# A change to a kernel

A Trainium2 kernel in Tile for eight cores. Each change is traced through the code before it is run; then its result is given, and at the end why.

## The inputs

From the reference program:

~~~python
kernel_name = 'mk_recurrent_d1_jaxref_r4_f74a61'
~~~

The reference program's inputs, by name, type and shape, before any split over the cores:

~~~text
L0_attn_x: bfloat16 [16, 512, 256]
L0_attn_W_down: bfloat16 [256, 128]
L0_attn_b_down: bfloat16 [128]
L0_attn_W_in: bfloat16 [128, 512]
L0_attn_conv_w: bfloat16 [256, 4]
L0_attn_conv_b: bfloat16 [256]
L0_attn_W_x: bfloat16 [256, 64]
L0_attn_W_dt: bfloat16 [32, 256]
L0_attn_b_dt: bfloat16 [256]
L0_attn_A_log: bfloat16 [256, 16]
L0_attn_D_skip: bfloat16 [256]
L0_attn_W_out: bfloat16 [256, 128]
L0_attn_ln_g: bfloat16 [128]
L0_attn_ln_b: bfloat16 [128]
L0_attn_W_up: bfloat16 [128, 256]
L0_attn_b_up: bfloat16 [256]
L0_ffn_gate: bfloat16 [256, 8]
L0_ffn_W1: bfloat16 [8, 256, 512]
L0_ffn_b1: bfloat16 [8, 512]
L0_ffn_W2: bfloat16 [8, 512, 256]
L0_ffn_b2: bfloat16 [8, 256]
~~~

## The kernel

This version passes the check below.

~~~python
from contextlib import ExitStack
from concourse import mybir, bass
from concourse.masks import make_identity
AF = mybir.ActivationFunctionType
Op = mybir.AluOpType
AX = mybir.AxisListType
BF = mybir.dt.bfloat16
F32 = mybir.dt.float32
ET = mybir.EngineType
D = 256
BD = 128
NST = 16
E = 8
H = 512
L = 512
NB = 2
T = NB * L
SEGS = ((0, 0, 512, 4, 512, 0), (1, 0, 384, 4, 384, 0), (1, 384, 128, 16, 130, 2))
UNITS = [(si, ng, d) for si, (_, _, _, gn, _, _) in enumerate(SEGS) for ng in range(NST // gn) for d in range(2)]
NU = len(UNITS)
ESET = "natural_log_exp_and_others"
def input_shard_spec():
    return {"L0_attn_x": (("core_a", "core_b", "hbm"), None, None)}
def kernel(tc, ins, outs):
    nc = tc.nc
    v, s, g, pe, sy = nc.vector, nc.scalar, nc.gpsimd, nc.tensor, nc.sync
    ins = {k: a[tuple(slice(None) for _ in a.shape)] for k, a in ins.items()}
    out = outs[0][:, :, :]
    P = "L0_attn_"
    xbc_d = nc.dram_tensor("xbc_d", (NB, 32, L), BF)
    gt_d = nc.dram_tensor("gt_d", (NB, E, L), BF)
    with ExitStack() as es:
        cp = es.enter_context(tc.sbuf_pool(name="const", bufs=1))
        wk = es.enter_context(tc.sbuf_pool(name="work", bufs=2))
        pp = es.enter_context(tc.psum_pool(name="ps", bufs=1))
        es.enter_context(tc.manual_schedule(engines={ET.PE, ET.Activation, ET.DVE, ET.Pool, ET.SP}))
        def mm(dtype=F32, shape=(128, 512)):
            return pp.tile(list(shape), dtype, name="mm", tag="mm", bufs=4)
        def dep(a, b):
            tc.add_manual_dep(a.ins, b.ins.name, mybir.DependencyInfo(mybir.DependencyClass.Sync, mybir.DependencyReason.DATA), reason="order")
        x_sb = cp.tile([128, 8, D], BF, name="x_sb")
        xsrc = ins[P + "x"].rearrange("b (j p) d -> p (b j) d", p=128)
        w_in = cp.tile([128, 512], BF, name="w_in")
        gate = cp.tile([128, 2, E], BF, name="gate")
        convw = wk.tile([128, 256, 4], BF, name="convw", tag="yz", bufs=1)
        w_down = cp.tile([128, 2, BD], BF, name="w_down")
        vec = cp.tile([128, 11], BF, name="vec")
        w_x = cp.tile([128, 2, 64], BF, name="w_x")
        w_dt = cp.tile([32, 256], BF, name="w_dt")
        alog = cp.tile([128, 2, NST], BF, name="alog")
        w1 = [cp.tile([128, 2, H], BF, name=f"w1_{e}") for e in range(E)]
        w2 = [cp.tile([128, 4, D], BF, name=f"w2_{e}") for e in range(E)]
        b1r = cp.tile([128, E, 128], BF, name="b1r")
        b2r = cp.tile([8, D], BF, name="b2r")
        w_out = cp.tile([128, 2, BD], BF, name="w_out")
        w_up = cp.tile([128, D], BF, name="w_up")
        w1s = ins["L0_ffn_W1"].rearrange("e (k p) h -> p e k h", p=128)
        w2s = ins["L0_ffn_W2"].rearrange("e (k p) d -> p e k d", p=128)
        def ld(o, i):
            sy.dma_start(out=o, in_=i)
        def load_expert(e):
            ld(w1[e][:], w1s[:, e])
            ld(w2[e][:], w2s[:, e])
        es.enter_context(nc.allow_non_contiguous_dma(reason="per-partition vectors"))
        for h in range(4):
            (sy if h % 2 == 0 else s).dma_start(out=x_sb[:, 2 * h:2 * h + 2, :], in_=xsrc[:, 2 * h:2 * h + 2, :])
        s.dma_start(out=w_in[:], in_=ins[P + "W_in"])
        s.dma_start(out=gate[:], in_=ins["L0_ffn_gate"].rearrange("(k p) e -> p k e", p=128))
        ld(w_down[:], ins[P + "W_down"].rearrange("(k p) m -> p k m", p=128))
        ld(vec[:, 0:1], ins[P + "b_down"].unsqueeze(1))
        ld(convw[:].rearrange("p d k -> p (d k)"), ins[P + "conv_w"].flatten().unsqueeze(0).to_broadcast([128, 1024]))
        ld(vec[:, 1:3], ins[P + "conv_b"].rearrange("(k p) -> p k", p=128))
        ld(w_x[:], ins[P + "W_x"].rearrange("(k p) m -> p k m", p=128))
        ld(w_dt[:], ins[P + "W_dt"])
        ld(vec[:, 3:5], ins[P + "b_dt"].rearrange("(k p) -> p k", p=128))
        ld(alog[:], ins[P + "A_log"].rearrange("(k p) n -> p k n", p=128))
        ld(vec[:, 5:7], ins[P + "D_skip"].rearrange("(k p) -> p k", p=128))
        b1v = ins["L0_ffn_b1"].rearrange("e (m h) -> m e h", m=4)
        for r in range(4):
            ld(b1r[32 * r:32 * r + 1], b1v[r:r + 1])
        ld(b2r[:], ins["L0_ffn_b2"])
        load_expert(0)
        load_expert(1)
        ld(vec[:, 7:8], ins[P + "ln_g"].unsqueeze(1))
        ld(vec[:, 8:9], ins[P + "ln_b"].unsqueeze(1))
        ld(vec[:, 9:11], ins[P + "b_up"].rearrange("(k p) -> p k", p=128))
        ld(w_out[:], ins[P + "W_out"].rearrange("(k p) m -> p k m", p=128))
        ld(w_up[:], ins[P + "W_up"])
        ident = cp.tile([128, 128], BF, name="ident")
        make_identity(nc, ident[:])
        ones = cp.tile([128, 512], BF, name="ones")
        eps = cp.tile([128, 1], F32, name="eps")
        mhalf = cp.tile([128, 4], F32, name="mhalf")
        hp = cp.tile([128, NB, 4 + L], BF, name="hp")
        inv128 = cp.tile([128, 128], BF, name="inv128")
        dA = [cp.tile([128, 2080], F32, name=f"dA{i}") for i in range(3)]
        junk = cp.tile([128, 1], F32, name="junk")
        v.memset(eps[:], 1e-5)
        v.memset(ones[:], 1.0)
        v.memset(mhalf[:], -0.5)
        v.memset(hp[:, :, 0:4], 0.0)
        v.memset(inv128[:], 1.0 / BD)
        for t in dA:
            v.memset(t[:, 0:2048].rearrange("p (n t) -> p n t", n=4)[:, :, 0:1], 0.0)
        s.activation(junk[:], eps[:], AF.Sqrt)
        def warm(n):
            w = mm()
            for _ in range(n):
                pe.matmul(w[:], lhsT=ones[:, 0:128], rhs=ones[:], start=True, stop=True)
        st = cp.tile([128, 8, 6], F32, name="st")
        mv = cp.tile([128, 8, 2], F32, name="mv")
        rstd = cp.tile([128, 8], F32, name="rstd")
        sd = cp.tile([128, 8], F32, name="sd")
        xn = wk.tile([128, 8, D], BF, name="xn", tag="hc", bufs=2)
        xnT = cp.tile([128, 2, T], BF, name="xnT")
        xT = wk.tile([128, 2, T], BF, name="xT", tag="hs", bufs=2)
        vecf = cp.tile([128, 11], F32, name="vecf")
        wk4 = cp.tile([128, 4, 256], BF, name="wk4")
        def transposes(src, j2):
            pt = mm(BF, (128, 2, 2, 128))
            for jj in range(2):
                for k in range(2):
                    pe.transpose(pt[:, k, jj, :], src[:, 2 * j2 + jj, 128 * k:128 * k + 128], ident[:])
            return pt
        def evac(eng, dst, j2, pt):
            o, i = dst[:, :, 256 * j2:256 * j2 + 256], pt[:].rearrange("p k j t -> p k (j t)")
            if eng is s:
                s.copy(o, i)
            else:
                v.tensor_copy(out=o, in_=i)
        def stats(*js):
            for j in js:
                v.bn_stats(out=st[:, j, :], in_=x_sb[:, j, :])
        def aggr(b):
            for j in range(4 * b, 4 * b + 4):
                v.bn_aggr(out=mv[:, j, :], in_=st[:, j, :])
        def norm(*js):
            for j in js:
                v.tensor_scalar(out=xn[:, j, :], in0=x_sb[:, j, :], scalar1=mv[:, j, 0:1], scalar2=rstd[:, j:j + 1],
                                op0=Op.subtract, op1=Op.mult)
        xc = cp.tile([128, 2, NB, L], BF, name="xc")
        zs = cp.tile([128, 2, NB, L], BF, name="zs")
        dt = cp.tile([128, 2, NB, L], BF, name="dt")
        dtx = cp.tile([128, 2, NB, L], BF, name="dtx")
        xd = cp.tile([64, NB, L], BF, name="xd")
        def down(b, eng):
            ph = mm()
            for k in range(2):
                pe.matmul(ph[:], lhsT=w_down[:, k, :], rhs=xnT[:, k, L * b:L * b + L], start=(k == 0), stop=(k == 1))
            if eng is s:
                s.activation(hp[:, b, 4:4 + L], ph[:], AF.Identity, bias=vecf[:, 0:1])
            else:
                v.tensor_scalar(out=hp[:, b, 4:4 + L], in0=ph[:], scalar1=vecf[:, 0:1], scalar2=None, op0=Op.add)
        def conv(b, d):
            pc = mm()
            for k in range(4):
                pe.matmul(pc[:], lhsT=wk4[:, k, 128 * d:128 * d + 128], rhs=hp[:, b, 1 + k:1 + k + L], start=(k == 0), stop=(k == 3))
            s.activation(xc[:, d, b, :], pc[:], AF.Silu, bias=vecf[:, 1 + d:2 + d])
        def zproj(b, d):
            pz = mm()
            pe.matmul(pz[:], lhsT=w_in[:, 256 + 128 * d:384 + 128 * d], rhs=hp[:, b, 4:4 + L], start=True, stop=True)
            s.activation(zs[:, d, b, :], pz[:], AF.Silu)
        def xproj(b):
            px = mm(F32, (64, 512))
            for d in range(2):
                pe.matmul(px[:], lhsT=w_x[:, d, :], rhs=xc[:, d, b, :], start=(d == 0), stop=(d == 1))
            v.tensor_copy(out=xd[:, b, :], in_=px[:])
            ld(xbc_d[b], xd[32:64, b, :])
        def dtproj(b):
            for d in range(2):
                pd = mm()
                pe.matmul(pd[:], lhsT=w_dt[:, 128 * d:128 * d + 128], rhs=xd[0:32, b, :], start=True, stop=True)
                s.activation(dt[:, d, b, :], pd[:], AF.Softplus, bias=vecf[:, 3 + d:4 + d])
        def dtxmul(b, d):
            v.tensor_tensor(out=dtx[:, d, b, :], in0=dt[:, d, b, :], in1=xc[:, d, b, :], op=Op.mult)
        cs = cp.tile([128, E], F32, name="cs")
        lgt = cp.tile([128, 8, E], F32, name="lgt")
        t8 = cp.tile([128, 8, E], F32, name="t8")
        u8 = cp.tile([128, 8, E], F32, name="u8")
        mx = cp.tile([128, 8, 8], F32, name="mx")
        sm = cp.tile([128, 8], F32, name="sm")
        gb = cp.tile([128, NB, 4, E], BF, name="gb")
        gbc = [cp.tile([128, E, L], BF, name=f"gbc{b}") for b in range(NB)]
        gT = cp.tile([8, NB, L], BF, name="gT")
        sel8 = cp.tile([8, 2, 128], BF, name="sel8")
        B8 = [128, 8, E]
        def logits(lg_ps, js):
            for j in js:
                for k in range(2):
                    pe.matmul(lg_ps[:, j, :], lhsT=xT[:, k, 128 * j:128 * j + 128], rhs=gate[:, k, :], start=(k == 0), stop=(k == 1))
        def gate1(lg_ps):
            v.tensor_copy(out=cs[:], in_=lg_ps[:, 8, :])
            v.tensor_tensor(out=t8[:], in0=mv[:, :, 0:1].to_broadcast(B8), in1=cs[:].unsqueeze(1).to_broadcast(B8), op=Op.mult)
            v.tensor_tensor(out=lgt[:], in0=lg_ps[:, 0:8, :], in1=t8[:], op=Op.subtract)
            v.tensor_tensor(out=lgt[:], in0=lgt[:], in1=rstd[:].unsqueeze(2).to_broadcast(B8), op=Op.mult)
            for j in range(8):
                v.max(out=mx[:, j, :], in_=lgt[:, j, :])
            v.tensor_tensor(out=t8[:], in0=lgt[:], in1=mx[:, :, 0:1].to_broadcast(B8), op=Op.subtract)
            v.tensor_tensor(out=lgt[:], in0=lgt[:], in1=mx[:, :, 1:2].to_broadcast(B8), op=Op.is_ge)
        def gate_tanh():
            s.activation(t8[:], t8[:], AF.Tanh, scale=0.5)
        def gate2():
            v.tensor_scalar(out=u8[:], in0=t8[:], scalar1=-1.0, scalar2=1.0, op0=Op.mult, op1=Op.add)
            v.reciprocal(out=u8[:], in_=u8[:])
            v.scalar_tensor_tensor(out=t8[:].rearrange("p a b -> p (a b)"), in0=t8[:].rearrange("p a b -> p (a b)"), scalar=1.0,
                                   in1=u8[:].rearrange("p a b -> p (a b)"), op0=Op.add, op1=Op.mult)
            v.reduce_sum(out=sm[:], in_=t8[:], axis=AX.X)
            v.reciprocal(out=sm[:], in_=sm[:])
            v.tensor_tensor(out=t8[:], in0=t8[:], in1=lgt[:], op=Op.mult)
            v.tensor_tensor(out=t8[:], in0=t8[:], in1=sm[:].unsqueeze(2).to_broadcast(B8), op=Op.mult)
            v.reduce_sum(out=sm[:], in_=t8[:], axis=AX.X)
            v.tensor_scalar(out=sm[:], in0=sm[:], scalar1=1e-12, scalar2=None, op0=Op.max)
            v.reciprocal(out=sm[:], in_=sm[:])
            v.tensor_tensor(out=gb[:].rearrange("p b j e -> p (b j) e"), in0=t8[:], in1=sm[:].unsqueeze(2).to_broadcast(B8), op=Op.mult)
        def gate3():
            gt_ps = mm(BF, (8, NB, L))
            for b in range(NB):
                for j in range(4):
                    pe.transpose(gt_ps[:, b, 128 * j:128 * j + 128], gb[:, b, j, :], ident[:])
            v.tensor_copy(out=gT[:], in_=gt_ps[:])
            ld(gt_d[:, :, :].rearrange("b e t -> e b t"), gT[:])
        def gate_pe(e):
            pg = mm()
            pe.matmul(pg[:], lhsT=sel8[:, e, :], rhs=gT[:, 0, :], start=True, stop=True)
            v.tensor_copy(out=gbc[0][:, e, :], in_=pg[:])
        def gate_bc(b, e0, e1):
            ld(gbc[b][:, e0:e1], gt_d[b, e0:e1].unsqueeze(0).to_broadcast([128, e1 - e0, L]))
        Am = cp.tile([128, 2, NST], F32, name="Am")
        diagD = cp.tile([128, 2, 128], BF, name="diagD")
        carry = cp.tile([128, 2, NST], BF, name="carry")
        ypsum = {}
        bcs = {}
        bxs = {}
        hts = {}
        hcs = {}
        def geo(u):
            si, ng, d = UNITS[u]
            b, t0, n, gn, w, pad = SEGS[si]
            return si, ng, d, b, t0, n, gn, w, pad
        def view(t, u):
            _, _, _, _, _, n, gn, w, pad = geo(u)
            return t[:, 0:gn * w].rearrange("p (n t) -> p n t", n=gn)
        def bcload(si, ng, which, i0=0, i1=None):
            b, t0, n, gn, w, pad = SEGS[si]
            i1 = i1 or gn
            key = (si, ng, which)
            if key not in bcs:
                bcs[key] = wk.tile([128, 2048], BF, name="bt" if which == 0 else "ct")
            o = bcs[key][:, 0:gn * n].rearrange("p (n t) -> p n t", n=gn)[:, i0:i1]
            n0 = 16 * which + ng * gn
            ld(o, xbc_d[b, n0 + i0:n0 + i1, t0:t0 + n].unsqueeze(0).to_broadcast([128, i1 - i0, n]))
        def bcview(si, ng, which):
            b, t0, n, gn, w, pad = SEGS[si]
            return bcs[(si, ng, which)][:, 0:gn * n].rearrange("p (n t) -> p n t", n=gn)
        def dazero(u):
            _, _, _, _, _, n, gn, w, pad = geo(u)
            v.memset(view(dA[u % 3], u)[:, :, 0:max(pad, 1)], 0.0)
        def exps(u, i0=0, i1=None):
            si, ng, d, b, t0, n, gn, w, pad = geo(u)
            o = view(dA[u % 3], u)
            c0 = 0 if pad else 1
            for i in range(i0, i1 or gn):
                s.activation(o[:, i, pad + c0:pad + n], dt[:, d, b, t0 + c0:t0 + n], AF.Exp, scale=Am[:, d, ng * gn + i:ng * gn + i + 1])
        def bmul(u, eng, i0=0, i1=None):
            si, ng, d, b, t0, n, gn, w, pad = geo(u)
            i1 = i1 or gn
            if i0 == 0:
                bxs[u] = wk.tile([128, 2080], BF, name="bx", bufs=3)
            eng.tensor_tensor(out=view(bxs[u], u)[:, i0:i1, pad:pad + n],
                              in0=dtx[:, d, b, t0:t0 + n].unsqueeze(1).to_broadcast([128, i1 - i0, n]),
                              in1=bcview(si, ng, 0)[:, i0:i1], op=Op.mult)
        def scan(u, i0=0, i1=None):
            si, ng, d, b, t0, n, gn, w, pad = geo(u)
            i1 = i1 or gn
            if i0 == 0:
                hts[u] = wk.tile([128, 2080], BF, name="ht")
                if pad:
                    v.tensor_copy(out=view(bxs[u], u)[:, :, 0:pad], in_=carry[:, d, :].unsqueeze(2).to_broadcast([128, NST, pad]))
            f = lambda t: t[:, i0 * w:i1 * w]
            v.tensor_tensor_scan(out=f(hts[u]), data0=f(dA[u % 3]), data1=f(bxs[u]), initial=0.0, op0=Op.mult, op1=Op.add)
        def keep(u):
            si, ng, d, b, t0, n, gn, w, pad = geo(u)
            if si == 1:
                v.tensor_copy(out=carry[:, d, ng * gn:ng * gn + gn], in_=view(hts[u], u)[:, :, n - 1])
        def cmul(u, i0=0, i1=None):
            si, ng, d, b, t0, n, gn, w, pad = geo(u)
            i1 = i1 or gn
            if i0 == 0:
                hcs[u] = wk.tile([128, 2048], BF, name="hc", tag="hc", bufs=2)
            o = hcs[u][:, 0:gn * n].rearrange("p (n t) -> p n t", n=gn)
            v.tensor_tensor(out=o[:, i0:i1], in0=view(hts[u], u)[:, i0:i1, pad:pad + n], in1=bcview(si, ng, 1)[:, i0:i1], op=Op.mult)
        def ysum(u, i0=0, i1=None):
            si, ng, d, b, t0, n, gn, w, pad = geo(u)
            i1 = i1 or gn
            if t0 == 0 and ng == 0 and i0 == 0:
                ypsum[(b, d)] = pp.tile([128, L], F32, name=f"y{d}", tag=f"y{d}")
            yp = ypsum[(b, d)][:, t0:t0 + n]
            if ng == 0 and i0 == 0:
                pe.matmul(yp, lhsT=diagD[:, d, :], rhs=xc[:, d, b, t0:t0 + n], start=True, stop=False)
            hv = hcs[u][:, 0:gn * n].rearrange("p (n t) -> p n t", n=gn)
            for i in range(i0, i1):
                pe.matmul(yp, lhsT=ident[:], rhs=hv[:, i, :], start=False, stop=(ng * gn + i == NST - 1))
        oacc = {}
        xgs = {}
        hss = {}
        rel = [None]
        def xgate(f, eng):
            b, e = f // E, f % E
            xgs[f] = wk.tile([128, 2, L], BF, name="xg")
            eng.tensor_tensor(out=xgs[f][:], in0=xnT[:, :, L * b:L * b + L],
                              in1=gbc[b][:, e, :].unsqueeze(1).to_broadcast([128, 2, L]), op=Op.mult)
        def ffn1(f):
            b, e = f // E, f % E
            hs = hss[f] = wk.tile([128, 4, L], BF, name="hs", tag="hs", bufs=2)
            ph = [mm() for _ in range(4)]
            for m in range(4):
                i = pe.matmul(ph[m][:], lhsT=b1r[32 * m:32 * m + 1, e, :], rhs=gbc[b][32 * m:32 * m + 1, e, :], start=True, stop=False)
                if rel[0] is not None:
                    dep(i, rel[0])
            for m in range(4):
                for k in range(2):
                    pe.matmul(ph[m][:], lhsT=w1[e][:, k, 128 * m:128 * m + 128], rhs=xgs[f][:, k, :], start=False, stop=(k == 1))
                rel[0] = s.activation(hs[:, m, :], ph[m][:], AF.Relu)
        def ffn2(f):
            b, e = f // E, f % E
            if e == 0:
                oacc[b] = [pp.tile([128, L], F32, name=f"oacc{dh}", tag=f"oacc{dh}") for dh in range(2)]
                for dh in range(2):
                    pe.matmul(oacc[b][dh][:], lhsT=b2r[:, 128 * dh:128 * dh + 128], rhs=gT[:, b, :], start=True, stop=False)
            for k in range(4):
                for dh in range(2):
                    pe.matmul(oacc[b][dh][:], lhsT=w2[e][:, k, 128 * dh:128 * dh + 128], rhs=hss[f][:, k, :],
                              start=False, stop=(e == E - 1 and k == 3))
        wo_c = cp.tile([128, 2, BD], BF, name="wo_c")
        wom = cp.tile([128, 2], F32, name="wom")
        wup_g = cp.tile([128, D], BF, name="wup_g")
        biasT = cp.tile([128, 2], F32, name="biasT")
        every = cp.tile([128, 8 * 4 * D], BF, name="every")
        def tail_weights():
            g.tensor_scalar(out=wup_g[:], in0=w_up[:], scalar1=vecf[:, 7:8], scalar2=None, op0=Op.mult)
            v.reduce_sum(out=wom[:], in_=w_out[:], axis=AX.X)
            v.tensor_scalar(out=wom[:], in0=wom[:], scalar1=1.0 / BD, scalar2=None, op0=Op.mult)
            for k in range(2):
                v.tensor_scalar(out=wo_c[:, k], in0=w_out[:, k], scalar1=wom[:, k:k + 1], scalar2=None, op0=Op.subtract)
        def tail_bias():
            pb = mm(F32, (128, 2))
            for dh in range(2):
                pe.matmul(pb[:, dh:dh + 1], lhsT=w_up[:, 128 * dh:128 * dh + 128], rhs=vec[:, 8:9], start=True, stop=True)
            v.tensor_tensor(out=biasT[:], in0=pb[:], in1=vecf[:, 9:11], op=Op.add)
        gsT = {}
        tl = {}
        def ffn_end(b):
            gsT[b] = wk.tile([128, 2, L], BF, name="gsT", bufs=1)
            for dh in range(2):
                s.activation(gsT[b][:, dh, :], oacc[b][dh][:], AF.Silu)
            s.preload_act_table_set(ESET)
        def fin_yz(si):
            b, t0, n = SEGS[si][0:3]
            tl[si] = dict(yz=wk.tile([128, 2, L], BF, name="yz", tag="yz", bufs=1))
            for d in range(2):
                v.tensor_tensor(out=tl[si]["yz"][:, d, 0:n], in0=ypsum[(b, d)][:, t0:t0 + n], in1=zs[:, d, b, t0:t0 + n], op=Op.mult)
        def fin_out(si):
            n, t = SEGS[si][2], tl[si]
            pm = mm()
            for d in range(2):
                pe.matmul(pm[:, 0:n], lhsT=wo_c[:, d, :], rhs=t["yz"][:, d, 0:n], start=(d == 0), stop=(d == 1))
            t["mc"] = wk.tile([128, L], BF, name="mc", bufs=1)
            t["sq"] = wk.tile([128, L], BF, name="sq", bufs=1)
            s.activation(t["sq"][:, 0:n], pm[:, 0:n], AF.Square)
            s.copy(t["mc"][:, 0:n], pm[:, 0:n])
        def fin_var(si):
            n, t = SEGS[si][2], tl[si]
            pv = mm()
            pe.matmul(pv[:, 0:n], lhsT=inv128[:], rhs=t["sq"][:, 0:n], start=True, stop=True)
            rs = wk.tile([128, L], F32, name="rs", bufs=1)
            s.activation(rs[:, 0:n], pv[:, 0:n], AF.Ln, bias=eps[:])
            s.activation(rs[:, 0:n], rs[:, 0:n], AF.Exp, scale=-0.5)
            t["mcn"] = wk.tile([128, L], BF, name="mcn", bufs=1)
            v.tensor_tensor(out=t["mcn"][:, 0:n], in0=t["mc"][:, 0:n], in1=rs[:, 0:n], op=Op.mult)
        def fin_up(si):
            (b, t0, n), t = SEGS[si][0:3], tl[si]
            t["pr"] = wk.tile([128, 2, L], BF, name="pr", bufs=1)
            for dh in range(2):
                pu = mm()
                pe.matmul(pu[:, 0:n], lhsT=wup_g[:, 128 * dh:128 * dh + 128], rhs=t["mcn"][:, 0:n], start=True, stop=True)
                v.scalar_tensor_tensor(out=t["pr"][:, dh, 0:n], in0=pu[:, 0:n], scalar=biasT[:, dh:dh + 1],
                                       in1=gsT[b][:, dh, t0:t0 + n], op0=Op.add, op1=Op.mult)
        def fin_tok(si):
            (b, t0, n), t = SEGS[si][0:3], tl[si]
            t["ob"] = wk.tile([128, 4, D], BF, name="ob", bufs=1)
            nj = n // 128
            for j0 in range(0, nj, 2):
                jn = min(2, nj - j0)
                po = mm(F32, (128, 2, D))
                for j in range(j0, j0 + jn):
                    for dh in range(2):
                        c = slice(128 * dh, 128 * dh + 128)
                        pe.matmul(po[:, j - j0, c], lhsT=ident[:], rhs=x_sb[:, 4 * b + t0 // 128 + j, c], start=True, stop=False)
                        pe.matmul(po[:, j - j0, c], lhsT=t["pr"][:, dh, 128 * j:128 * j + 128], rhs=ident[:],
                                  start=False, stop=True)
                s.copy(t["ob"][:, j0:j0 + jn, :], po[:, 0:jn, :])
        def ev_view(si):
            b, t0, n = SEGS[si][0:3]
            f = n // 128 * D
            o = 8 * (t0 // 128 * D)
            return every[:, o:o + 8 * f].rearrange("p (r f) -> p r f", r=8), f
        def exchange(cc, recv, si):
            ev, f = ev_view(si)
            cc.remote_dma_broadcast_einops(ev, tl[si]["ob"][:].rearrange("p j d -> p (j d)")[:, 0:f], remote_sem=recv, repeat="R p f -> S p R f")
            cc.wait_inc(recv, 16, acquire=[ev])
        def store(si):
            b, t0, n = SEGS[si][0:3]
            ev, f = ev_view(si)
            dst = out.rearrange("(r b) t d -> b r t d", b=NB)[b][:, t0:t0 + n, :].rearrange("r (j p) d -> p r j d", p=128)
            if n == 128:
                ld(dst[:, :, 0, :], ev)
            else:
                for r in range(8):
                    ld(dst[:, r], ev[:, r, :].rearrange("p (j d) -> p j d", d=D))
        warm(4)
        stats(0, 1)
        pts = [transposes(x_sb, 0)]
        stats(2, 3)
        pts.append(transposes(x_sb, 1))
        evac(s, xT, 0, pts[0])
        aggr(0)
        s.activation(sd[:, 0:4], mv[:, 0:4, 1], AF.Sqrt, bias=eps[:])
        evac(s, xT, 1, pts[1])
        stats(4)
        g.tensor_tensor(out=wk4[:], in0=w_in[:, 0:256].unsqueeze(1).to_broadcast([128, 4, 256]),
                        in1=convw[:].rearrange("p d k -> p k d"), op=Op.mult)
        g.tensor_copy(out=vecf[:, 0:5], in_=vec[:, 0:5])
        pts.append(transposes(x_sb, 2))
        v.reciprocal(out=rstd[:, 0:4], in_=sd[:, 0:4])
        norm(0, 1, 2, 3)
        warm(4)
        pts.append(transposes(xn, 0))
        evac(s, xnT, 0, pts[3])
        pts.append(transposes(xn, 1))
        evac(v, xnT, 1, pts[4])
        warm(1)
        down(0, s)
        stats(5, 6, 7)
        aggr(1)
        s.activation(sd[:, 4:8], mv[:, 4:8, 1], AF.Sqrt, bias=eps[:])
        s.preload_act_table_set("silu_and_others")
        v.reciprocal(out=rstd[:, 4:8], in_=sd[:, 4:8])
        for j in range(4, 8):
            g.tensor_scalar(out=xn[:, j, :], in0=x_sb[:, j, :], scalar1=mv[:, j, 0:1], scalar2=rstd[:, j:j + 1],
                            op0=Op.subtract, op1=Op.mult)
        lg_ps = pp.tile([128, 9, E], F32, name="lg", tag="y0")
        logits(lg_ps, range(0, 4))
        pts.append(transposes(x_sb, 3))
        evac(v, xT, 2, pts[2])
        evac(v, xT, 3, pts[5])
        conv(0, 0)
        conv(0, 1)
        logits(lg_ps, range(4, 8))
        for k in range(2):
            pe.matmul(lg_ps[:, 8, :], lhsT=ones[:, 0:128], rhs=gate[:, k, :], start=(k == 0), stop=(k == 1))
        gate1(lg_ps)
        xproj(0)
        for w in range(2):
            for i0 in (0, 2):
                bcload(0, 0, w, i0, i0 + 2)
        gate_tanh()
        s.preload_act_table_set("softplus")
        dtproj(0)
        s.preload_act_table_set(ESET)
        warm(4)
        gate2()
        dtxmul(0, 0)
        dtxmul(0, 1)
        g.tensor_copy(out=sel8[:], in_=ident[0:8, 0:2].unsqueeze(2).to_broadcast([8, 2, 128]))
        s.activation(Am[:], alog[:], AF.Exp)
        g.tensor_scalar(out=Am[:], in0=Am[:], scalar1=-1.0, scalar2=None, op0=Op.mult)
        gate3()
        exps(0)
        gate_pe(0)
        bmul(0, v, 0, 2)
        gate_pe(1)
        xgate(0, v)
        gate_bc(0, 2, 4)
        bmul(0, v, 2, 4)
        g.tensor_copy(out=vecf[:, 5:11], in_=vec[:, 5:11])
        for k in range(2):
            g.tensor_scalar(out=diagD[:, k], in0=ident[:], scalar1=vecf[:, 5 + k:6 + k], scalar2=None, op0=Op.mult)
        xgate(1, g)
        warm(3)
        scan(0, 0, 2)
        scan(0, 2, 4)
        bmul(1, v)
        bcload(0, 1, 0)
        load_expert(2)
        bcload(0, 1, 1)
        gate_bc(0, 4, 8)
        load_expert(3)
        PAIRS = [(0, k) for k in range(4)] + [(1, k) for k in range(4)] + [(2, 0)]
        dve_us = {0: 5.6, 1: 4.3, 2: 5.7}
        def mamba(u):
            if u % 2 == 0 and u // 2 + 2 < len(PAIRS):
                bcload(*PAIRS[u // 2 + 2], 0)
            if u == 0:
                exps(1)
            if u + 2 < NU:
                if u + 2 >= 8 and (u + 2 < 11 or u + 2 >= 16):
                    dazero(u + 2)
                exps(u + 2)
                bmul(u + 2, v if u + 2 == 4 else g)
            if u > 0:
                scan(u)
                cmul(u - 1)
                keep(u)
            if u % 2 == 0 and 0 < u // 2 and u // 2 + 1 < len(PAIRS):
                bcload(*PAIRS[u // 2 + 1], 1)
        def b1_norm():
            p2, p3 = transposes(xn, 2), transposes(xn, 3)
            evac(s, xnT, 2, p2)
            evac(s, xnT, 3, p3)
            down(1, s)
        def b1_conv():
            s.preload_act_table_set("silu_and_others")
            for d in range(2):
                conv(1, d)
            for d in range(2):
                zproj(0, d)
            s.preload_act_table_set(ESET)
        def b1_dt():
            s.preload_act_table_set("softplus")
            dtproj(1)
            s.preload_act_table_set(ESET)
        def b1_dtx():
            dtxmul(1, 0)
            dtxmul(1, 1)
        def b0_silu():
            s.preload_act_table_set("silu_and_others")
            for d in range(2):
                zproj(1, d)
            ffn_end(0)
        pieces = {0: [b1_norm], 1: [b1_conv], 2: [lambda: xproj(1)], 3: [b1_dt], 4: [b1_dtx, tail_weights], 5: [tail_bias]}
        def ffn(f, ys):
            ffn1(f)
            if f + 2 < 2 * E:
                xgate(f + 2, g)
            for u in ys:
                ysum(u)
            for p in pieces.get(f, []):
                p()
            if f > 0:
                ffn2(f - 1)
            if f == E:
                b0_silu()
            if f + 4 < E:
                load_expert(f + 4)
            if f == 1:
                gate_bc(1, 0, 4)
            if f == 3:
                gate_bc(1, 4, 8)
        tP, tD = 0.0, 4.5
        u = f = 0
        left = []
        while u < 16 or f < 2 * E:
            if f < 2 * E and (tP <= tD or u >= 16):
                ys = [k for k, t in left if t <= tP + 3.0]
                left = [(k, t) for k, t in left if t > tP + 3.0]
                ffn(f, ys)
                tP += 4.7 + 1.05 * len(ys) + (2.0 if f < 4 else 0)
                if 7 in ys:
                    fin_yz(0)
                    for i, p in enumerate((fin_out, fin_var, fin_up, fin_tok)):
                        pieces.setdefault(max(f + 1 + i, E - 1 + i), []).append(lambda p=p: p(0))
                f += 1
            else:
                mamba(u)
                if u > 0:
                    tD += dve_us[UNITS[u][0]]
                    left.append((u - 1, tD))
                u += 1
        assert max(pieces) < 2 * E, pieces.keys()
        with tc.collective(replica_groups=[list(range(8))], shared_outs=[every[:]], sems=1) as cc:
            exchange(cc, cc.sems[0], 0)
        store(0)
        ffn2(2 * E - 1)
        ffn_end(1)
        cmul(15)
        for k, _ in left:
            ysum(k)
        ysum(15)
        scan(16)
        fin_yz(1)
        fin_out(1)
        fin_var(1)
        cmul(16)
        ysum(16)
        scan(17, 0, 8)
        fin_up(1)
        fin_tok(1)
        with tc.collective(replica_groups=[list(range(8))], shared_outs=[every[:]], sems=2) as cc:
            exchange(cc, cc.sems[0], 1)
            store(1)
            scan(17, 8, 16)
            cmul(17, 0, 8)
            ysum(17, 0, 8)
            cmul(17, 8, 16)
            ysum(17, 8, 16)
            fin_yz(2)
            fin_out(2)
            fin_var(2)
            fin_up(2)
            fin_tok(2)
            exchange(cc, cc.sems[1], 2)
        store(2)
~~~

## The check

Each version is built for the chip and then run in the instruction-level simulator with its race detector on. The run must end, and the outputs must be finite and agree with the reference within bounds. A version can fail by a data race, a semaphore race, a deadlock, NaN or inf, wrong values, a read of memory that it has not written, or a refusal by the build. The simulator fills memory that was never written with NaN and refuses most reads of bytes that still belong to an earlier tile. Tile gives a tile its slot at its first write; tiles of one tag take their slots in the order in which the code first writes them, while other ready work may be reordered; a deadlock over slots is found when the kernel is built. The race detector takes semaphore waits and drains, with what follows from them, as order. Queue order serves between TensorE's matmuls and transposes, except in the row-tile case below; on another engine it does not order a compute instruction's write after an earlier compute instruction's read, whatever the distance. It also counts as data races, when nothing orders them, two engines on one PSUM bank and 32-partition quadrant, reads included; two matmuls from different row tiles of one tiling mode into one bank and quadrant; and two Pool instructions in which different Q7 cores both read or both write the same 16 partitions, the cores being counted from each operand's start partition. A wait on an engine's compute instruction covers its earlier compute instructions. Most reads of SBUF or PSUM bytes last written under another tensor's name are refused, padding included.

## Change 1, to the kernel above

~~~diff
--- before.py
+++ after.py
@@ -64,45 +64,43 @@
         es.enter_context(nc.allow_non_contiguous_dma(reason="per-partition vectors"))
         for h in range(4):
             (sy if h % 2 == 0 else s).dma_start(out=x_sb[:, 2 * h:2 * h + 2, :], in_=xsrc[:, 2 * h:2 * h + 2, :])
-        s.dma_start(out=w_in[:], in_=ins[P + "W_in"])
-        s.dma_start(out=gate[:], in_=ins["L0_ffn_gate"].rearrange("(k p) e -> p k e", p=128))
+        ld(alog[:], ins[P + "A_log"].rearrange("(k p) n -> p k n", p=128))
         ld(w_down[:], ins[P + "W_down"].rearrange("(k p) m -> p k m", p=128))
+        ld(w_in[:], ins[P + "W_in"])
+        ld(convw[:].rearrange("p d k -> p (d k)"), ins[P + "conv_w"].flatten().unsqueeze(0).to_broadcast([128, 1024]))
+        ld(gate[:], ins["L0_ffn_gate"].rearrange("(k p) e -> p k e", p=128))
         ld(vec[:, 0:1], ins[P + "b_down"].unsqueeze(1))
-        ld(convw[:].rearrange("p d k -> p (d k)"), ins[P + "conv_w"].flatten().unsqueeze(0).to_broadcast([128, 1024]))
         ld(vec[:, 1:3], ins[P + "conv_b"].rearrange("(k p) -> p k", p=128))
         ld(w_x[:], ins[P + "W_x"].rearrange("(k p) m -> p k m", p=128))
         ld(w_dt[:], ins[P + "W_dt"])
         ld(vec[:, 3:5], ins[P + "b_dt"].rearrange("(k p) -> p k", p=128))
-        ld(alog[:], ins[P + "A_log"].rearrange("(k p) n -> p k n", p=128))
-        ld(vec[:, 5:7], ins[P + "D_skip"].rearrange("(k p) -> p k", p=128))
+        load_expert(0)
         b1v = ins["L0_ffn_b1"].rearrange("e (m h) -> m e h", m=4)
         for r in range(4):
             ld(b1r[32 * r:32 * r + 1], b1v[r:r + 1])
         ld(b2r[:], ins["L0_ffn_b2"])
-        load_expert(0)
         load_expert(1)
-        ld(vec[:, 7:8], ins[P + "ln_g"].unsqueeze(1))
-        ld(vec[:, 8:9], ins[P + "ln_b"].unsqueeze(1))
-        ld(vec[:, 9:11], ins[P + "b_up"].rearrange("(k p) -> p k", p=128))
-        ld(w_out[:], ins[P + "W_out"].rearrange("(k p) m -> p k m", p=128))
-        ld(w_up[:], ins[P + "W_up"])
+        def load_late():
+            ld(vec[:, 5:7], ins[P + "D_skip"].rearrange("(k p) -> p k", p=128))
+            ld(vec[:, 7:8], ins[P + "ln_g"].unsqueeze(1))
+            ld(vec[:, 8:9], ins[P + "ln_b"].unsqueeze(1))
+            ld(vec[:, 9:11], ins[P + "b_up"].rearrange("(k p) -> p k", p=128))
+            ld(w_out[:], ins[P + "W_out"].rearrange("(k p) m -> p k m", p=128))
+            ld(w_up[:], ins[P + "W_up"])
         ident = cp.tile([128, 128], BF, name="ident")
         make_identity(nc, ident[:])
         ones = cp.tile([128, 512], BF, name="ones")
         eps = cp.tile([128, 1], F32, name="eps")
-        mhalf = cp.tile([128, 4], F32, name="mhalf")
         hp = cp.tile([128, NB, 4 + L], BF, name="hp")
         inv128 = cp.tile([128, 128], BF, name="inv128")
         dA = [cp.tile([128, 2080], F32, name=f"dA{i}") for i in range(3)]
-        junk = cp.tile([128, 1], F32, name="junk")
         v.memset(eps[:], 1e-5)
         v.memset(ones[:], 1.0)
-        v.memset(mhalf[:], -0.5)
         v.memset(hp[:, :, 0:4], 0.0)
         v.memset(inv128[:], 1.0 / BD)
         for t in dA:
             v.memset(t[:, 0:2048].rearrange("p (n t) -> p n t", n=4)[:, :, 0:1], 0.0)
-        s.activation(junk[:], eps[:], AF.Sqrt)
+        s.preload_act_table_set(ESET)
         def warm(n):
             w = mm()
             for _ in range(n):
@@ -179,10 +177,12 @@
         u8 = cp.tile([128, 8, E], F32, name="u8")
         mx = cp.tile([128, 8, 8], F32, name="mx")
         sm = cp.tile([128, 8], F32, name="sm")
+        s2 = cp.tile([128, 8], F32, name="s2")
         gb = cp.tile([128, NB, 4, E], BF, name="gb")
         gbc = [cp.tile([128, E, L], BF, name=f"gbc{b}") for b in range(NB)]
         gT = cp.tile([8, NB, L], BF, name="gT")
         sel8 = cp.tile([8, 2, 128], BF, name="sel8")
+        sel = cp.tile([64, 4, 128], BF, name="sel")
         B8 = [128, 8, E]
         def logits(lg_ps, js):
             for j in js:
@@ -205,11 +205,9 @@
             v.scalar_tensor_tensor(out=t8[:].rearrange("p a b -> p (a b)"), in0=t8[:].rearrange("p a b -> p (a b)"), scalar=1.0,
                                    in1=u8[:].rearrange("p a b -> p (a b)"), op0=Op.add, op1=Op.mult)
             v.reduce_sum(out=sm[:], in_=t8[:], axis=AX.X)
-            v.reciprocal(out=sm[:], in_=sm[:])
             v.tensor_tensor(out=t8[:], in0=t8[:], in1=lgt[:], op=Op.mult)
-            v.tensor_tensor(out=t8[:], in0=t8[:], in1=sm[:].unsqueeze(2).to_broadcast(B8), op=Op.mult)
-            v.reduce_sum(out=sm[:], in_=t8[:], axis=AX.X)
-            v.tensor_scalar(out=sm[:], in0=sm[:], scalar1=1e-12, scalar2=None, op0=Op.max)
+            v.reduce_sum(out=s2[:], in_=t8[:], axis=AX.X)
+            v.scalar_tensor_tensor(out=sm[:], in0=sm[:], scalar=1e-12, in1=s2[:], op0=Op.mult, op1=Op.max)
             v.reciprocal(out=sm[:], in_=sm[:])
             v.tensor_tensor(out=gb[:].rearrange("p b j e -> p (b j) e"), in0=t8[:], in1=sm[:].unsqueeze(2).to_broadcast(B8), op=Op.mult)
         def gate3():
@@ -217,12 +215,16 @@
             for b in range(NB):
                 for j in range(4):
                     pe.transpose(gt_ps[:, b, 128 * j:128 * j + 128], gb[:, b, j, :], ident[:])
-            v.tensor_copy(out=gT[:], in_=gt_ps[:])
+            v.tensor_copy(out=gT[:, 0, :], in_=gt_ps[:, 0, :])
+            s.copy(gT[:, 1, :], gt_ps[:, 1, :])
             ld(gt_d[:, :, :].rearrange("b e t -> e b t"), gT[:])
-        def gate_pe(e):
+        def gate_pe(e, eng):
             pg = mm()
             pe.matmul(pg[:], lhsT=sel8[:, e, :], rhs=gT[:, 0, :], start=True, stop=True)
-            v.tensor_copy(out=gbc[0][:, e, :], in_=pg[:])
+            if eng is s:
+                s.copy(gbc[0][:, e, :], pg[:])
+            else:
+                v.tensor_copy(out=gbc[0][:, e, :], in_=pg[:])
         def gate_bc(b, e0, e1):
             ld(gbc[b][:, e0:e1], gt_d[b, e0:e1].unsqueeze(0).to_broadcast([128, e1 - e0, L]))
         Am = cp.tile([128, 2, NST], F32, name="Am")
@@ -417,95 +419,103 @@
             else:
                 for r in range(8):
                     ld(dst[:, r], ev[:, r, :].rearrange("p (j d) -> p j d", d=D))
+        def rstd_of(b):
+            c = slice(4 * b, 4 * b + 4)
+            s.activation(sd[:, c], mv[:, c, 1], AF.Ln, bias=eps[:])
+            s.activation(rstd[:, c], sd[:, c], AF.Exp, scale=-0.5)
         warm(4)
         stats(0, 1)
         pts = [transposes(x_sb, 0)]
         stats(2, 3)
         pts.append(transposes(x_sb, 1))
+        s.activation(Am[:], alog[:], AF.Exp)
+        g.tensor_scalar(out=Am[:], in0=Am[:], scalar1=-1.0, scalar2=None, op0=Op.mult)
+        aggr(0)
+        rstd_of(0)
         evac(s, xT, 0, pts[0])
-        aggr(0)
-        s.activation(sd[:, 0:4], mv[:, 0:4, 1], AF.Sqrt, bias=eps[:])
         evac(s, xT, 1, pts[1])
         stats(4)
         g.tensor_tensor(out=wk4[:], in0=w_in[:, 0:256].unsqueeze(1).to_broadcast([128, 4, 256]),
                         in1=convw[:].rearrange("p d k -> p k d"), op=Op.mult)
         g.tensor_copy(out=vecf[:, 0:5], in_=vec[:, 0:5])
         pts.append(transposes(x_sb, 2))
-        v.reciprocal(out=rstd[:, 0:4], in_=sd[:, 0:4])
         norm(0, 1, 2, 3)
-        warm(4)
-        pts.append(transposes(xn, 0))
-        evac(s, xnT, 0, pts[3])
-        pts.append(transposes(xn, 1))
-        evac(v, xnT, 1, pts[4])
+        warm(3)
+        pts.append(transposes(x_sb, 3))
+        ptn = [transposes(xn, 0)]
+        evac(s, xnT, 0, ptn[0])
+        ptn.append(transposes(xn, 1))
+        evac(v, xnT, 1, ptn[1])
+        evac(s, xT, 2, pts[2])
         warm(1)
         down(0, s)
         stats(5, 6, 7)
+        lg_ps = pp.tile([128, 9, E], F32, name="lg", tag="y0")
+        logits(lg_ps, range(0, 6))
+        for k in range(2):
+            pe.matmul(lg_ps[:, 8, :], lhsT=ones[:, 0:128], rhs=gate[:, k, :], start=(k == 0), stop=(k == 1))
         aggr(1)
-        s.activation(sd[:, 4:8], mv[:, 4:8, 1], AF.Sqrt, bias=eps[:])
+        rstd_of(1)
         s.preload_act_table_set("silu_and_others")
-        v.reciprocal(out=rstd[:, 4:8], in_=sd[:, 4:8])
+        evac(v, xT, 3, pts[3])
         for j in range(4, 8):
             g.tensor_scalar(out=xn[:, j, :], in0=x_sb[:, j, :], scalar1=mv[:, j, 0:1], scalar2=rstd[:, j:j + 1],
                             op0=Op.subtract, op1=Op.mult)
-        lg_ps = pp.tile([128, 9, E], F32, name="lg", tag="y0")
-        logits(lg_ps, range(0, 4))
-        pts.append(transposes(x_sb, 3))
-        evac(v, xT, 2, pts[2])
-        evac(v, xT, 3, pts[5])
         conv(0, 0)
+        logits(lg_ps, range(6, 8))
         conv(0, 1)
-        logits(lg_ps, range(4, 8))
-        for k in range(2):
-            pe.matmul(lg_ps[:, 8, :], lhsT=ones[:, 0:128], rhs=gate[:, k, :], start=(k == 0), stop=(k == 1))
         gate1(lg_ps)
-        xproj(0)
-        for w in range(2):
-            for i0 in (0, 2):
-                bcload(0, 0, w, i0, i0 + 2)
         gate_tanh()
         s.preload_act_table_set("softplus")
+        xproj(0)
+        bcload(0, 0, 0)
         dtproj(0)
         s.preload_act_table_set(ESET)
-        warm(4)
+        g.tensor_copy(out=sel[:], in_=ident[0:64, 32:36].unsqueeze(2).to_broadcast([64, 4, 128]))
+        g.tensor_copy(out=sel8[:], in_=ident[0:8, 0:2].unsqueeze(2).to_broadcast([8, 2, 128]))
+        pbs = []
+        for i in range(4):
+            pb = pp.tile([128, L], F32, name="pb", tag=("y1", "oacc0", "oacc1", "mm")[i], bufs=(1, 1, 1, 4)[i])
+            pe.matmul(pb[:], lhsT=sel[:, i, :], rhs=xd[:, 0, :], start=True, stop=True)
+            pbs.append(pb)
+        warm(3)
         gate2()
         dtxmul(0, 0)
-        dtxmul(0, 1)
-        g.tensor_copy(out=sel8[:], in_=ident[0:8, 0:2].unsqueeze(2).to_broadcast([8, 2, 128]))
-        s.activation(Am[:], alog[:], AF.Exp)
-        g.tensor_scalar(out=Am[:], in0=Am[:], scalar1=-1.0, scalar2=None, op0=Op.mult)
         gate3()
+        bxs[0] = wk.tile([128, 2080], BF, name="bx", bufs=3)
+        def bx0(i):
+            v.tensor_tensor(out=bxs[0][:, 512 * i:512 * i + 512], in0=dtx[:, 0, 0, :], in1=pbs[i][:], op=Op.mult)
+        bx0(0)
+        gate_pe(0, v)
         exps(0)
-        gate_pe(0)
-        bmul(0, v, 0, 2)
-        gate_pe(1)
+        bx0(1)
         xgate(0, v)
-        gate_bc(0, 2, 4)
-        bmul(0, v, 2, 4)
-        g.tensor_copy(out=vecf[:, 5:11], in_=vec[:, 5:11])
-        for k in range(2):
-            g.tensor_scalar(out=diagD[:, k], in0=ident[:], scalar1=vecf[:, 5 + k:6 + k], scalar2=None, op0=Op.mult)
-        xgate(1, g)
         warm(3)
         scan(0, 0, 2)
+        bx0(2)
+        bx0(3)
+        dtxmul(0, 1)
         scan(0, 2, 4)
-        bmul(1, v)
+        gate_pe(1, s)
+        exps(1)
+        gate_bc(0, 2, 4)
+        bcload(0, 0, 1)
         bcload(0, 1, 0)
         load_expert(2)
         bcload(0, 1, 1)
         gate_bc(0, 4, 8)
+        load_late()
         load_expert(3)
+        xgate(1, g)
+        bmul(1, v)
         PAIRS = [(0, k) for k in range(4)] + [(1, k) for k in range(4)] + [(2, 0)]
         dve_us = {0: 5.6, 1: 4.3, 2: 5.7}
         def mamba(u):
             if u % 2 == 0 and u // 2 + 2 < len(PAIRS):
                 bcload(*PAIRS[u // 2 + 2], 0)
-            if u == 0:
-                exps(1)
             if u + 2 < NU:
                 if u + 2 >= 8 and (u + 2 < 11 or u + 2 >= 16):
                     dazero(u + 2)
-                exps(u + 2)
                 bmul(u + 2, v if u + 2 == 4 else g)
             if u > 0:
                 scan(u)
@@ -537,7 +547,11 @@
             for d in range(2):
                 zproj(1, d)
             ffn_end(0)
-        pieces = {0: [b1_norm], 1: [b1_conv], 2: [lambda: xproj(1)], 3: [b1_dt], 4: [b1_dtx, tail_weights], 5: [tail_bias]}
+        def late_consts():
+            g.tensor_copy(out=vecf[:, 5:11], in_=vec[:, 5:11])
+            for k in range(2):
+                g.tensor_scalar(out=diagD[:, k], in0=ident[:], scalar1=vecf[:, 5 + k:6 + k], scalar2=None, op0=Op.mult)
+        pieces = {0: [late_consts], 1: [b1_norm], 2: [b1_conv, lambda: xproj(1)], 3: [b1_dt], 4: [b1_dtx], 5: [tail_weights], 6: [tail_bias]}
         def ffn(f, ys):
             ffn1(f)
             if f + 2 < 2 * E:
@@ -556,9 +570,15 @@
                 gate_bc(1, 0, 4)
             if f == 3:
                 gate_bc(1, 4, 8)
-        tP, tD = 0.0, 4.5
+        tP, tD = 0.0, 5.0
         u = f = 0
         left = []
+        tS = {k: 0 for k in range(2)}
+        t = tD
+        for k in range(1, NU):
+            t += dve_us[UNITS[k][0]]
+            tS[k + 1] = t
+        nexp = 2
         while u < 16 or f < 2 * E:
             if f < 2 * E and (tP <= tD or u >= 16):
                 ys = [k for k, t in left if t <= tP + 3.0]
@@ -576,6 +596,12 @@
                     tD += dve_us[UNITS[u][0]]
                     left.append((u - 1, tD))
                 u += 1
+            while nexp < NU and nexp <= u + 1 and (tS[nexp] <= tP + 8.0 or u >= nexp):
+                exps(nexp)
+                nexp += 1
+        while nexp < NU:
+            exps(nexp)
+            nexp += 1
         assert max(pieces) < 2 * E, pieces.keys()
         with tc.collective(replica_groups=[list(range(8))], shared_outs=[every[:]], sems=1) as cc:
             exchange(cc, cc.sems[0], 0)
~~~

### Trace

1. The hunks, in order.
 - Input DMAs are reordered: `w_in` and `gate` move to sync, `alog` moves first, and six loads go into `load_late()`. `mhalf` and `junk` go. The first table set becomes `ESET`.
 - `s2` and `sel` are added, and `gate2` is rewritten. `gate3` splits its evacuation between v and s. `gate_pe` takes an engine.
 - `rstd_of` uses Ln and Exp. The prologue is reordered. Four `pbs` go into tags y1, oacc0, oacc1 and mm, and `bx0` replaces `bmul(0)`.
 - `exps` leaves `mamba`. `late_consts` is added and, of the batch-1 pieces, `b1_norm` and `b1_conv` shift. `tS`/`nexp` now place the exps.

2. Late loads: are bytes read before they are written? `vec[:, 5:11]`, `w_out` and `w_up` are filled by `load_late()`, traced before the main loop. Their readers are `late_consts` (f=0), `tail_weights` (f=5) and `tail_bias` (f=6), all later. `vecf[:, 0:5]` reads only the early `vec` columns. `alog` is loaded before `s.activation(Am[:], alog[:], AF.Exp)`. No printed line reads `mhalf` or `junk`. Every source precedes its reader.

3. `gate2`. The old weight is (t·m/S) / max(sum(t·m)/S, 1e-12). The new one is t·m / max(1e-12·S, sum(t·m)), by `scalar=1e-12, in1=s2[:], op0=Op.mult, op1=Op.max`. Multiplying through by S gives the same value. `rstd_of` computes exp(-0.5·ln(var+eps)), the same quantity as 1/sqrt(var+eps).

4. `gate3`: v reads `gt_ps[:, 0, :]` and s reads `gt_ps[:, 1, :]`. The tile is 8 partitions by 1024 bf16, one 2 KiB bank, one quadrant. Can the reads collide? The Trainium skill's PSUM page counts read against read by two engines as a collision. Both reads are of one tile, and Tile's bank tracker serializes any same-bank pair of two engines within a tensor. So the second read gets a wait. `gT` is then fully written before the `gt_d` store.

5. mm slots in the prologue, 4 buffers, taken strictly in turn as the worst case: warm, pts0, pts1, pts2, warm, pts3, ptn0, ptn1, warm, down.
 - pts3 needs pts0 evacuated, and ptn0 needs pts1; both evacs come earlier on s.
 - ptn1 needs pts2, evacuated by s right after ptn0's evac, which does not need ptn1.
 - `down` needs pts3. Its evac on v follows ptn1's evac, `stats` and `aggr(1)`, none of which needs `down`.
 No cycle. `logits(lg_ps, range(0, 6))` reads xT columns 0..767, filled by evacs 0, 1 and 2; j=6,7 follow evac 3.

6. `sel`: `ident[0:64, 32:36]` gives ones at partition 32+i, so each matmul broadcasts row 32+i of `xd`. `xbc_d` is `xd[32:64]`, and `bcload(0,0,0)` starts at row 0, so `pbs[i]` is B row i. K=64, both operands at partition 0, and a 512-column fp32 output fill one bank. `bx0` has one PSUM and one SBUF input, legal on VectorE. It writes 512i to 512i+511, the layout that `scan(0)` reads with w=512 and pad=0. Columns 2048..2079 are not read.

7. Slots around `pbs`. Banks: 4 mm plus y0, y1, oacc0, oacc1 make 8. The y1 and oacc copies are last read by `bx0(0..2)`, before the first `ysum` and `ffn2`. The mm one is held until `bx0(3)`. After it come warm, gt_ps, pg0, then a `warm(3)` that may need its slot. On v, `xgate(0)`, `scan(0,0,2)`, `bx0(2)` and `bx0(3)` need nothing from that warm. `gate_pe(1, s)` and `ffn1(0)` come later. No cycle.

8. Row tiles: `gate_pe` uses K=8 at row 0 and `b1r` K=1 at row 32m, perhaps in a reused bank. The earlier pg is read by v or s, and the slot's release depends on that reader, so an engine wait separates the two matmuls. From the second expert on, `dep(i, rel[0])` also stands.

9. Main loop by hand, tP=0, tD=5.
 - ffn0 (tP 6.7), mamba0, mamba1 (tD 10.6), ffn1 (13.4), mamba2 (16.2).
 - ffn2 with ys 0,1 (22.2), mamba3 (21.8), mamba4 (27.4), ffn3 (29.95), mamba5 (33.0), ffn4 (35.7), mamba6 (38.6).
 `diagD` is written in ffn0; its first use is in ffn2. `xproj(1)` is in ffn2, and the first batch-1 `bcload` is in mamba4. `dtx` for batch 1 is in ffn4; `bmul(8)` is in mamba6. `dt` for batch 1 is in ffn3, and `exps(8)` needs u≥7, after mamba6.

10. `xn` shares tag hc with 2 buffers. `cmul(0)` in mamba1 takes the second slot, and `cmul(1)` in mamba2 needs xn's. `b1_norm` moved to ffn1. Does its last read come too late? The order found is mamba1, ffn1, mamba2, so the transposes precede `cmul(1)`. Before `b1_norm`, PE needs `xgs[1]`, which g makes without `cmul(1)`.

11. `exps` order. `exps(k)` is emitted only with u≥k-1, after mamba(k-2), which holds `dazero(k)` where there is one and, past mamba(0), `scan(k-2)`; so `scan(k-3)`, last user of `dA[k % 3]`, is traced too. When u=k, `u >= nexp` forces it before `mamba(k)`. At the end u=16 forces exps(16), and the trailing while covers 17, whose `dazero` was in mamba15. `tS` has keys up to 18. No scan lacks its exponentials.

12. Further trips: ffn5 (42.5), mamba7 (44.2), ffn6 (48.25), mamba8 (48.5), ffn7 with ys=[7]. `fin_yz(0)` follows, before `ysum(8)` in ffn8 takes the y0 slot. Final pieces land at 8, 9, 10 and 11; `fin_up` at 10 follows `ffn_end(0)` at f=8. `zs` for batch 0 dates from ffn2, `wo_c` from f=5, `biasT` from f=6. The assert holds.

13. Space: const sums to about 134848 bytes and work to 70976 before the change, 205824 in all. `sel` adds 1024 and `s2` 32; two small tiles go. About 206816 against about 208 KiB leaves some 6 KB.

14. Weighing: the riskiest new accesses are the two-engine read of `gt_ps`, closed by same-tensor bank serialization, and the moved `xn` read, closed by ffn1 preceding mamba2. Nothing found leads to a failure, so a pass is forecast.

Verdict before the run: it passes the check (chance of passing: 82 in 100).

### Result

The version passed the check.

## Why change 1 passed

A near version produced NaN or inf:

~~~text
concourse.bass_interp.WorkerFailure: Worker process crashed during simulation: 1 (exit code 1), 2 (exit code 1), 3 (exit code 1), 4 (exit code 1), 5 (exit code 1), 6 (exit code 1), 7 (exit code 1), 8 (exit code 1)
Worker 1 raised bass_rust.NonfiniteError: xbc_d has 196608 nan elements, 100%
(The other workers' errors are in this exception's `raised`, and on stderr.)
~~~

From that version to this one:

~~~diff
--- before.py
+++ after.py
@@ -552,5 +552,5 @@
             for k in range(2):
                 g.tensor_scalar(out=diagD[:, k], in0=ident[:], scalar1=vecf[:, 5 + k:6 + k], scalar2=None, op0=Op.mult)
-        pieces = {0: [late_consts], 1: [b1_norm], 2: [b1_conv], 3: [lambda: xproj(1)], 4: [b1_dt], 5: [b1_dtx, tail_weights], 6: [tail_bias]}
+        pieces = {0: [late_consts], 1: [b1_norm], 2: [b1_conv, lambda: xproj(1)], 3: [b1_dt], 4: [b1_dtx], 5: [tail_weights], 6: [tail_bias]}
         def ffn(f, ys):
             ffn1(f)
~~~

The change could most easily have broken on host order. The rule is from the code: which piece runs before which `mamba` is fixed by the `tP`/`tD` loop, and a load of DRAM bytes traced before their store has nothing to wait for.

The recounted order is ffn0, mamba0, mamba1, ffn1, mamba2, ffn2, mamba3, mamba4, ffn3, mamba5, ffn4, mamba6, ffn5. `mamba(4)` issues `bcload(*PAIRS[u // 2 + 2], 0)` with `PAIRS[4]` = (1, 0), the first read of `xbc_d[1]`. The only writer is `xproj(1)`, through `ld(xbc_d[b], xd[32:64, b, :])`. In this version `2: [b1_conv, lambda: xproj(1)]` puts it in ffn2, with only `mamba(3)` traced between it and the read.

The near version had `3: [lambda: xproj(1)]`, so the store came in ffn3, after `mamba(4)`. Its message counts 196608 NaN elements in `xbc_d`, 100%. One segment-1 `bcload` covers 128 × 4 × 384 = 196608 elements, which matches a broadcast of wholly unwritten DRAM. The message names only the tensor, but `bcload(1, 0, 0)` is the only segment-1 load traced before that store.

That version also had `b1_dtx` in ffn5, after `bmul(8)` in `mamba(6)`. This would be a second unwritten read, masked by the first (not run); here `b1_dtx` is in ffn4.

On a chip. No chip run of this version is shown, and a pass in the simulator leaves that open.

The trace in hindsight. The forecast was right. Step 9 decided it: it ran the loop by hand and placed `xproj(1)` in ffn2 ahead of the first batch-1 `bcload` in mamba4, and `b1_dtx` in ffn4 ahead of `bmul(8)` in mamba6. These are the two orders that the near version breaks. The recount gives the same times, from 6.7 and 10.6 through 48.25 and 48.5, and the same space total of 206816 bytes.

Step 11 is loose on the last two units: by the loop's times `exps(16)` comes out at u=15 and `exps(17)` at u=16 through the `tS` test, so the forced case and the trailing `while` are only backstops.

Step 14 named the `gt_ps` reads and the `xn` read as riskiest, while the order of step 9 is what the near run shows failing. Step 8 left bank reuse at "perhaps"; the pass settles for the checker that it raises no report, as it does for the slots of steps 5, 7 and 10.

To carry over. When a change moves producer pieces between slots of a host-side interleaving loop, run that loop with its real numbers and check that each DRAM or SBUF producer is traced before its first reader, prefetching loads included.
